# A change to a kernel

A Trainium2 kernel in raw Bass. Each change is traced through the code before it is run; then its result is given, and at the end why.

## The inputs

From the reference program:

~~~python
kernel_name = 'mk_early_fusion_d1_tok_img768_r4_4321bd'
~~~

The reference program's inputs, by name, type and shape:

~~~text
x: float32 [4, 3, 64, 64]
txt: float32 [4, 128, 192]
L0_tok_conv_w: float32 [192, 3, 4, 4]
L0_tok_conv_b: float32 [192]
L0_tok_k_w: float32 [96, 192]
L0_tok_k_b: float32 [96]
L0_tok_v_w: float32 [96, 192]
L0_tok_v_b: float32 [96]
L0_tok_q_w: float32 [96, 192]
L0_tok_q_b: float32 [96]
L0_tok_proj_w: float32 [192, 96]
L0_tok_proj_b: float32 [192]
L0_attn_Wqkv: float32 [192, 576]
L0_attn_bqkv: float32 [576]
L0_attn_Wb1: float32 [192, 128]
L0_attn_Wb2: float32 [128, 60]
L0_attn_temperature: float32 [1]
L0_attn_Wproj: float32 [192, 192]
L0_attn_bproj: float32 [192]
L0_attn_ln_w: float32 [192]
L0_attn_ln_b: float32 [192]
L0_attn_mn_w: float32 [16]
L0_attn_mn_b: float32 [16]
L0_ffn_router_w: float32 [8, 192]
L0_ffn_w1: float32 [8, 512, 192]
L0_ffn_w2: float32 [8, 192, 512]
~~~

## The kernel

This version passes the check below. Parts that the changes do not touch are left out, as marked.

~~~python
from contextlib import ExitStack
from math import log, prod
import concourse.bass as bass
from concourse import mybir
ALU = mybir.AluOpType
ACT = mybir.ActivationFunctionType
F32 = mybir.dt.float32
F16 = mybir.dt.float16
BF16 = mybir.dt.bfloat16
I32 = mybir.dt.int32
U32 = mybir.dt.uint32
AX_X = mybir.AxisListType.X
P = 128
B = 4
NI = 256
D = 192
DC = D // 2
KD = 96
NP1 = 3 * 4 * 4 + 1
CT = 3
T = B * CT
IT = NI // P
H = 12
DH = D // H
SLOT = 4 * DH
# ... lines 26 to 29 left out
FS = 4.0
HIDDEN = -1e30
VE = DH + 1
R = 128
# ... lines 34 to 54 left out
EPS = 1e-5
# ... lines 56 to 58 left out
def build(nc, A, x2_dram, y_dram, out):
    with ExitStack() as ctx:
        def sb(name, shape, dt=F32):
            return ctx.enter_context(nc.sbuf_tensor(name, shape, dt))
        def sem(name):
            return ctx.enter_context(nc.semaphore(name))
        bank = [ctx.enter_context(nc.psum_tensor(f"bank{i}", [P, 512], F32)) for i in range(8)]
        def parts_of(name, *shapes):
            sizes = [prod(s[1:]) for s in shapes]
            whole = places.setdefault(name, sb(name, [P, max_words[name]]) if name not in places else None)
            views, at_ = [], 0
            for shape, n in zip(shapes, sizes):
                view = whole[0:shape[0], at_:at_ + n]
                names = "abc"[:len(shape) - 1]
                if len(names) > 1:
                    view = view.rearrange("p (" + " ".join(names) + ") -> p " + " ".join(names), **dict(zip(names, shape[1:])))
                views.append(view)
                at_ += n
            assert at_ <= max_words[name]
            return views
        places = {}
        max_words = {"first_place": 2 * CT * D, "second_place": 2 * CT * D, "fourth_place": 2 * D, "third_place": 2 * (D + 2 * D + 3 * R + D)}
        wtok, btok, pjt = parts_of("first_place", (DC, 2, 3 * KD), (1, 3 * KD), (KD, D))
        (o,) = parts_of("first_place", (P, 2, CT * H * DH))
        o = o.rearrange("p b (h e) -> p b h e", e=DH)
        (bias_half,) = parts_of("first_place", (1, 3 * D))
        bias_half = bias_half.bitcast(F16).rearrange("p (v n) -> p v n", v=2)
        bq, pr = parts_of("second_place", (1, 3 * D), (P, T, 4 * H))
        (x2,) = parts_of("second_place", (P, 2, CT * D))
        x2 = x2.rearrange("p b (c d) -> p b c d", d=D)
        xn, eb, th, g1, g1T, xs = parts_of("third_place", (P, 2, D), (P, 2, 2 * D), (P, 2, R), (P, 2, R), (P, 2, P), (P, 2 * D))
        xs = xs.bitcast(F16).rearrange("p (b n) -> p b n", b=2)
        osq, keep, ls, ex, pb, tmp, selsum, tot, inc, sel2 = parts_of(
            "third_place", (P, 2, H * DH), (P, E, T), (P, T, E), (P, T, E), (P, T, E), (P, T, E), (P, T, E), (P, E, T), (P, E, T), (P, 2 * T * E))
        osq = osq.rearrange("p v (h e) -> p v h e", e=DH)
        sel2 = sel2.rearrange("p (k t e) -> p k t e", k=2, e=E)
        wv, pjb = parts_of("fourth_place", (NP1, D), (1, D))
        (passed,) = parts_of("fourth_place", (1, NSP, E))
        ident = sb("ident", [P, P])
        ident16 = sb("ident16", [P, P], F16)
        ident_b = sb("ident_b", [P, P], BF16)
        hidden = sb("hidden", [P, P], BF16)
        before = sb("before", [P, P])
        ones = sb("ones", [P, P])
        headmask = sb("headmask", [P, G, HG, VE])
# ... lines 104 to 109 left out
        cwb = sb("cwb", [DC, 2, NP1])
# ... lines 111 to 114 left out
        wq = at_half[:].rearrange("p v i g l -> p (v i g l)").bitcast(F32)[:, 0:2 * (3 * D + R + E)].rearrange("p (c n) -> p c n", c=2)
# ... lines 116 to 125 left out
        w_half = sb("w_half", [P, 2, 2, 3 * D + R + E], F16)
        lnw = sb("lnw", [P, 2])
        lnb = sb("lnb", [P, 2])
        wb2 = sb("wb2", [R, 4 * H])
        wp = sb("wp", [DC + 1, 2, D + E])
        mnw = sb("mnw", [DC, 1])
        mnb = sb("mnb", [DC, 1])
        bp = sb("bp", [DC + 1, D])
# ... lines 134 to 137 left out
        nwt = sb("nwt", [P, 6, CT * H])
# ... lines 139 to 142 left out
        qk = sb("qk", [P, T, 2 * H, 4, DH], F16)
# ... lines 144 to 148 left out
        wpT = [v[:].rearrange("p t h -> p (t h)")[0:DC, 0:2 * (DC + 1)].rearrange("p (k n) -> p k n", k=2) for v in (ga, gb)]
        v32 = sb("v32", [P, T * H, DH])
        vg = sb("vg", [P, T * H, 2, VE], F16)
        state = sb("state", [P, G * HG * VE])
        st_half = sb("st_half", [P, 2, 2, G * HG * VE], F16)
        den_sq = sb("den_sq", [P, 2, CT * H])
        den_eps = sb("den_eps", [P, 1])
        vmean = sb("vmean", [P, 2, H])
        oT = sb("oT", [DC + 1, CT, 2, P])
        xr = sb("xr", [P, 2 * CT, 2 * D], F16)
        wr = sb("wr", [DC, 2, E])
# ... lines 160 to 223 left out
        s_step = sem("step")
# ... lines 225 to 265 left out
        s_gated = sem("gated")
        s_vhigh_ready = sem("vhigh_ready")
        s_vg_ready = sem("vg_ready")
        s_t0_full = sem("t0_full")
        s_t0_free = sem("t0_free")
        s_t1_full = sem("t1_full")
        s_t1_free = sem("t1_free")
        s_at_mm = sem("at_mm")
        s_athigh_ready = sem("athigh_ready")
        s_atlow_ready = sem("atlow_ready")
        s_state_mm = sem("state_mm")
        s_state32 = sem("state32")
        s_sthigh_ready = sem("sthigh_ready")
        s_state_ready = sem("state_ready")
# ... lines 280 to 285 stand in the diff
        s_x2_ready = sem("x2_ready")
        s_last_oT_mm = sem("last_oT_mm")
        s_last_oT = sem("last_oT")
        s_last_proj = sem("last_proj")
        s_pair_proj = sem("pair_proj")
        s_r2_ready = sem("r2_ready")
        s_xhi_ready = sem("xhi_ready")
        s_xlo_ready = sem("xlo_ready")
        s_x2_stored = [sem(f"x2_stored{i}") for i in range(2)]
        s_w_loaded = [sem(f"w_loaded{i}") for i in range(2 * T // CT)]
        s_w_high = sem("w_high")
        s_w_low = sem("w_low")
        s_iota_ready = sem("iota_ready")
        s_ls_ready = sem("ls_ready")
# ... lines 300 to 331 left out
        PT = T - CT
# ... lines 333 to 339 left out
        use0, use1 = turns(4, PT), turns(5, PT - 2)
# ... lines 341 to 354 left out
        def twice(t, n):
            return eb[:, t % 2, n * D:(n + 1) * D].rearrange("p (h e) -> p h e", e=DH).unsqueeze(2).broadcast_to([P, H, 2, DH])
# ... lines 357 to 361 left out
        num = bank[6][:, 0:H * VE].rearrange("p (h e) -> p h e", e=VE)
        yt = [v[:, 0:T * D].rearrange("p (t d) -> p t d", t=T) for v in (v32[:].rearrange("p t e -> p (t e)"), late)]
        block = ctx.enter_context(nc.Block())
        @block.sync
        def _(sp):
# ... lines 367 to 382 left out
            for dst, src_ in ((wq[:, :, 0:3 * D + R], A["wq"]), (lnw[:], A["lnw"]), (lnb[:], A["lnb"]), (bq, A["bqkv"]),
                             (wb2[:], A["wb2"]), (wp[0:DC, :, 0:D], A["wp"]), (mnw[:], A["mnw"]), (mnb[:], A["mnb"]),
                             (bp[DC:DC + 1, :], A["bproj"]), (temp[:], A["temp"]), (wr[:], A["wr"])):
# ... lines 386 to 413 left out
        def _(pool):
# ... lines 415 to 419 left out
            pool.memset(ident[:], 0.0).then_inc(s_pool_step, 1)
# ... lines 421 to 425 left out
            pool.memset(ln_fs[:], log(FS)).then_inc(s_pool_step, 1)
            step[0] = 7
            pool.wait_ge(s_pool_step, 7)
            for m in (ident, ident16, ident_b):
# ... lines 430 to 435 left out
            link(pool.affine_select(out=headmask[:], in_=headmask[:], compare_op=ALU.is_ge, fill=0.0, base=0,
                                    pattern=[[0, G], [-SLOT, HG], [0, VE]], channel_multiplier=1))
            pool.affine_select(out=headmask[:], in_=headmask[:], compare_op=ALU.is_ge, fill=0.0, base=SLOT - 1,
                               pattern=[[0, G], [SLOT, HG], [0, VE]], channel_multiplier=-1).then_inc(s_const_ready, 1)
# ... lines 440 to 459 left out
            def gated_values(b):
                w = slice(b * CT * H, (b + 1) * CT * H)
                g_ = gate1[:].rearrange("p t h -> p (t h)")[:, w]
                pool.tensor_tensor(v32[:, w, :], v32[:, w, :], g_.unsqueeze(2).broadcast_to([P, CT * H, DH]), ALU.mult).then_inc(s_gated, 1)
            def values_low(b):
                w = slice(b * CT * H, (b + 1) * CT * H)
                pool.wait_ge(s_vhigh_ready, b + 1)
                pool.tensor_tensor(vg[:, w, 1, 0:DH], v32[:, w, :], vg[:, w, 0, 0:DH], ALU.subtract).then_inc(s_vg_ready, 1)
            def rows_low(b):
                pool.wait_ge(s_xhi_ready, 2 * (b + 1))
                xrow, xf = xr[:, b % 2 * CT:(b % 2 + 1) * CT, :], x2[:, b % 2, :, :]
                pool.tensor_tensor(xrow[:, :, P:2 * P], xf[:, :, 0:P], xrow[:, :, 0:P], ALU.subtract).then_inc(s_xlo_ready, 1)
                pool.tensor_tensor(xrow[:, :, P + D:2 * D], xf[:, :, P:D], xrow[:, :, 2 * P:P + D], ALU.subtract).then_inc(s_xlo_ready, 1)
# ... lines 473 to 478 stand in the diff
            pool.wait_ge(s_gated, 1)
            pool.wait_ge(s_vg_ready, 1)
            state_low(0)
            for t in range(1, T):
                if t < B:
                    pool.wait_ge(s_at_mm, 2 * t + 1)
                    gated_values(t)
# ... lines 486 to 491 stand in the diff
                    normed_heads(t // CT - 1)
                if t - 2 in rows_at:
                    pool.wait_ge(s_at_mm, 2 * t + 1)
                    rows_low(rows_at[t - 2])
            for b in range(1, B):
                rows_low(b)
            def gather(i):
                if i >= 4:
                    pool.wait_ge(s_xe_mm, i - 3)
                pool.indirect_dma_start(xg[:, i % 4, :], None, x2_dram, bass.IndirectOffsetOnAxis(ap=tok_row[:, i:i + 1], axis=0),
                                        bounds_check=NTOK - 1, oob_is_err=False).then_inc(s_gathered[i % 4], 16)
            def scatter(i):
                pool.wait_ge(s_y_ready, i + 1)
# ... lines 505 to 519 left out
        def _(pe):
# ... lines 521 to 557 left out
            def prob_t(b):
# ... lines 559 to 564 left out
                for n in range(IT):
                    for j in range(IT):
                        mm = pe.transpose(bank[2 + b % 2][:, j * NI + n * P:j * NI + (n + 1) * P], prob[:, b % 2, n, j * P:(j + 1) * P], ident[:])
# ... lines 568 to 588 left out
            for j in range(2):
                pe.matmul(bank[7][:, D:D + E], ones[0:DC, :], wr[:, j, :], start=(j == 0), stop=(j == 1))
# ... lines 591 to 595 left out
            for c in range(2):
                mm = pe.matmul(bank[7][DC:DC + 1, 0:D], mnb[:, 0:1], wp[0:DC, c, 0:D], start=(c == 0), stop=(c == 1))
# ... lines 598 to 607 left out
            for j in range(2):
                rows = DC + j
                for k in range(2):
                    c0 = (2 * j + k) * (DC + 1)
                    mm = pe.transpose(bank[7][0:DC, c0:c0 + rows], wp[0:rows, j, k * DC:(k + 1) * DC], ident[0:rows, 0:rows])
# ... lines 613 to 615 left out
            for j in range(2):
                rows = DC + j
# ... lines 618 to 630 left out
            def projected(out_, t, c0, c1):
                x_, w = xT[:, t % 2], w_half[:, :, :, c0:c1]
# ... lines 633 to 648 left out
            def values_hidden(t):
# ... lines 650 to 652 left out
                projected(bank[4 + t % 2][:, 0:D + R + E], t, 2 * D, 3 * D + R + E).then_inc(s_vb_mm, 1)
            def hidden_t(t):
# ... lines 655 to 657 left out
                pe.transpose(bank[6][:, 0:P], g1[:, t % 2, :], ident[:]).then_inc(s_gT_mm, 1)
# ... lines 659 to 690 left out
            def masked_scores(t, half):
# ... lines 692 to 697 left out
                for i in range(HG):
                    pe.matmul(bank[2 + 2 * half + i][:, 0:GB * P].rearrange("p (g l) -> p g l", g=GB), ident_b[:], hidden[:].unsqueeze(1).broadcast_to([P, GB, P]),
# ... lines 700 to 709 left out
            def state_step(t):
                b, c = divmod(t, CT)
                pe.wait_ge(s_vg_ready, b + 1)
                if t == 0:
                    pe.wait_ge(s_pr_ready, T)
                else:
                    pe.wait_ge(s_state32, b * 2 + c)
                for g in range(G):
                    for v in range(2):
                        mm = pe.matmul(bank[7][:, g * HG * VE:(g + 1) * HG * VE],
                                       qk[:, t, H + g * HG:H + (g + 1) * HG].rearrange("p h s e -> p (h s e)"),
                                       vg[:, t * H + g * HG:t * H + (g + 1) * HG, v, :],
                                       start=(c == 0 and g == 0 and v == 0), stop=(c == 1 and g == G - 1 and v == 1), skip_group_check=True)
                mm.then_inc(s_state_mm, 1)
            def state_numerators(t):
                b, c = divmod(t, CT)
                if t == 0:
# ... lines 727 to 732 stand in the diff
                        w = slice(g * HG * VE, (g + 1) * HG * VE)
                        for v in range(2):
                            mm = pe.matmul(num[:, g * HG:(g + 1) * HG, :], qT[:, t % 2, g * P:(g + 1) * P], st_half[:, (t - 1) % 2, v, w],
                                           start=(g == 0 and v == 0), stop=False, skip_group_check=True)
                    mm.then_inc(s_stnum_mm, 1)
            def numerators(t, half):
                c = t % CT
                for n in (2 * half, 2 * half + 1):
                    i, g0 = n % 2, n // 2 * GB
                    pe.wait_ge(s_atlow_ready, 4 * t + n + 1)
                    for g in range(g0, g0 + GB):
                        hh = g * HG + i
                        for a_, v in ((0, 0), (0, 1), (1, 0)):
                            mm = pe.matmul(num[:, hh, :], at_half[:, a_, i, g, :], vg[:, t * H + hh, v, :],
                                           start=(c == 0 and n == 0 and g == 0 and a_ == 0 and v == 0), stop=(n == 3 and g == G - 1 and a_ == 1), skip_group_check=True)
                    mm.then_inc(s_num_mm, 1)
            def outputs_t(t):
                b, c = divmod(t, CT)
                pe.wait_ge(s_t0_free, use0["o", t])
                pe.wait_ge(s_ohat_ready, b + 1)
                for j in range(2):
                    mm = pe.transpose(bank[0][0:DC, j * P:(j + 1) * P],
                                      o[:, b % 2, c * H:(c + 1) * H, :].rearrange("p h e -> p (h e)")[:, j * DC:(j + 1) * DC], ident[:])
                mm.then_inc(s_t0_full, 1)
            def project(t):
                pe.wait_ge(s_t0_free, use0["o", t] + 1)
                pe.wait_ge(s_t1_free, use1["o", t])
                if t == 0:
                    pe.wait_ge(s_wpr_ready, 2)
                for j in range(2):
                    mm = pe.matmul(bank[1][:, 0:D + E], oT[0:DC + j, t % 2, j, :], wp[0:DC + j, j, :], start=(j == 0), stop=(j == 1))
                mm.then_inc(s_t1_full, 1)
            masked_scores(0, 0)
            masked_scores(0, 1)
            heads_t(1)
            state_step(0)
            state_numerators(0)
            for t in range(T + 1):
                if t < T:
# ... lines 772 to 776 left out
                if t < T:
                    numerators(t, 1)
                if t + 1 < T:
                    masked_scores(t + 1, 1)
                if 0 <= t - 4 < PT:
                    outputs_t(t - 4)
                if 0 <= t - 5 < PT - 2:
                    project(t - 5)
                if t + 1 < T:
                    if (t + 1) % CT < 2:
                        state_step(t + 1)
                    state_numerators(t + 1)
            def last_outputs_t(i):
                mm = None
                for j in range(2):
                    c0 = i % 2 * 2 * P + j * P
                    mm = pe.transpose(bank[2 + i // 2][0:DC, c0:c0 + P],
                                      o[:, (B - 1) % 2, i * H:(i + 1) * H, :].rearrange("p h e -> p (h e)")[:, j * DC:(j + 1) * DC], ident[:])
                return mm
            def project_to(place, rows):
                mm = None
                for j in range(2):
                    mm = pe.matmul(place, rows[0:DC + j, j, :], wp[0:DC + j, j, :], start=(j == 0), stop=(j == 1))
                return mm
            def column(bk, n):
                return bank[bk][:, n * (D + E):(n + 1) * (D + E)]
            pe.wait_ge(s_atlow_ready, 4 * T)
            pe.wait_ge(s_t0_free, use0["o", PT - 1] + 1)
            project_to(column(5, 0), oT[:, (PT - 2) % 2])
            project_to(column(5, 1), oT[:, (PT - 1) % 2]).then_inc(s_pair_proj, 1)
            pe.wait_ge(s_ohat_ready, B)
            last_outputs_t(0)
            last_outputs_t(1).then_inc(s_last_oT_mm, 1)
            pe.wait_ge(s_last_oT, 1)
            project_to(column(4, 0), oT[:, 0])
            project_to(column(4, 1), oT[:, 1]).then_inc(s_last_proj, 1)
            pe.wait_ge(s_ohat_ready, B + 1)
# ... lines 814 to 910 left out
        def _(act):
            def weights_high(n):
                w, high, _low = staged(n)
                act.wait_ge(s_w_loaded[n], 16 * (2 if jobs[n][0] == "w1b" else 1))
                act.activation(high, w, ACT.Copy, scale=WS).then_inc(s_w_high, 1)
            for dst, src_ in ((wq[0:DC, 0, 3 * D + R:], A["wr"][:, 0, :]), (wq[DC:P, 0, 3 * D + R:], A["wr"][0:P - DC, 1, :]),
                              (wq[0:D - P, 1, 3 * D + R:], A["wr"][P - DC:DC, 1, :]), (wq[D - P:P, 1, 3 * D + R:], A["wr"][P - DC:DC, 1, :])):
                act.dma_start(dst, src_).then_inc(s_wr_loaded, 16)
            act.wait_ge(s_setup_mm, 2)
            act.activation(wv, bank[2][0:NP1, 0:D], ACT.Copy).then_inc(s_wv_ready, 1)
            for i in range(2):
                act.wait_ge(s_g_mm, i + 1)
                act.activation(gsb[:, i * 512:(i + 1) * 512], bank[7][0:NP1, :], ACT.Copy).then_inc(s_g_ready, 1)
# ... lines 924 to 927 left out
            for i in range(B):
                act.wait_ge(s_vp_mm, i + 1)
                act.activation(vs[:, i * IT:(i + 1) * IT, :].rearrange("p a d -> p (a d)"), bank[5 + i % 2][:, 0:IT * D], ACT.Copy).then_inc(s_vp_ready, 1)
# ... lines 931 to 938 left out
            def himg(b):
                act.wait_ge(s_himg_mm, b + 1)
                act.wait_ge(s_rinv_ready, b + 1)
                for n in range(IT):
                    i = b * IT + n
                    act.activation(h[:, b * CT + n, :], bank[5 + b % 2][:, n * D:(n + 1) * D], ACT.Copy, scale=rinv[:, i:i + 1]).then_inc(s_himg_ready, 1)
# ... lines 945 to 947 left out
            for b in range(B):
# ... lines 949 to 951 left out
                if b == 1:
                    act.wait_ge(s_wq_ready, 5)
                    act.activation(w_half[:, 0, :, :], wq, ACT.Copy).then_inc(s_wqhigh_ready, 1)
                    act.wait_ge(s_bq_ready, 1)
                    act.activation(bias_half[:, 0, :], bq, ACT.Copy).then_inc(s_wqhigh_ready, 1)
            act.wait_ge(s_wpT_mm, 2)
            for j in range(2):
                act.activation(wpT[j][:, :, 0:DC + j], bank[7][0:DC, 2 * j * (DC + 1):2 * (j + 1) * (DC + 1)].rearrange("p (k n) -> p k n", k=2)[:, :, 0:DC + j],
                               ACT.Copy).then_inc(s_wpT_ready, 1)
            act.wait_ge(s_wpr_mm, 1)
            for j in range(2):
                act.activation(wp[0:DC + j, j, D:D + E], bank[7][0:DC + j, 400 + j * E:400 + (j + 1) * E], ACT.Copy).then_inc(s_wpr_ready, 1)
            def x_high(t):
# ... lines 965 to 967 left out
                act.activation(xs[:, t % 2, 0:P], xn[:, t % 2, 0:P], ACT.Copy).then_inc(s_xhigh_ready, 1)
                act.activation(xs[:, t % 2, 2 * P:P + D], xn[:, t % 2, P:D], ACT.Copy).then_inc(s_xhigh_ready, 1)
            x_high(0)
            x_high(1)
            for t in range(T + 2):
                if t < T:
# ... lines 974 to 977 left out
                    act.activation(eb[:, t % 2, :], bank[2 + t % 2][:, 0:2 * D], ACT.Exp, bias=ln_fs[:, 0:1], scale=1.0 / FS).then_inc(s_exp_ready, 1)
# ... lines 979 to 983 left out
                    act.activation(th[:, t % 2, :], bank[4 + t % 2][:, D:D + R], ACT.Tanh, scale=sh[:, t:t + 1]).then_inc(s_tanh_ready, 1)
                    act.activation(v32[:, t * H:(t + 1) * H, :], bank[4 + t % 2][:, 0:D].rearrange("p (h e) -> p h e", e=DH), ACT.Copy,
                                   scale=1.0 / VS).then_inc(s_v_ready, 1)
                if 1 <= t <= T:
# ... lines 988 to 990 left out
                    act.activation(g1T[:, (t - 1) % 2, :], bank[6][:, 0:P], ACT.Copy).then_inc(s_gT_ready, 1)
                if t >= 2:
                    act.wait_ge(s_pr_mm, t - 1)
                    act.activation(pr[:, t - 2, :], bank[7][:, 0:4 * H], ACT.Copy, scale=sh[:, t - 2:t - 1]).then_inc(s_pr_ready, 1)
                if t < T:
# ... lines 996 to 998 left out
                    for n in range(2):
                        act.activation(half_of(t, n, 0), twice(t, n), ACT.Copy).then_inc(s_fhigh_ready, 1)
            def heads_t(t):
# ... lines 1002 to 1006 left out
                act.activation(qT[:, t % 2, :], bank[0][:, 0:G * P // 2].bitcast(F16), ACT.Copy).then_inc(s_t0_free, 1)
                act.wait_ge(s_t1_full, use1["tr", t] + 1)
                act.activation(kT[:, t % 2, :], bank[1][:, 0:G * P // 2].bitcast(F16), ACT.Copy).then_inc(s_t1_free, 1)
# ... lines 1010 to 1025 left out
            def values_high(b):
                act.wait_ge(s_gated, b + 1)
                act.activation(vg[:, b * CT * H:(b + 1) * CT * H, 0, 0:DH], v32[:, b * CT * H:(b + 1) * CT * H, :], ACT.Copy).then_inc(s_vhigh_ready, 1)
            def rows_high(b):
                act.wait_ge(s_r2_ready, (1, 2, 2, 3)[b])
                if b >= 2:
                    act.wait_ge(s_xlo_ready, 2 * (b - 1))
                for t in range(b * CT, (b + 1) * CT):
                    act.activation(x2[:, b % 2, t % CT, :], h[:, t, :], ACT.Identity, bias=nwt[:, 4, t:t + 1], scale=r2[:, t:t + 1]).then_inc(s_x2_ready, 1)
                act.wait_ge(s_x2_ready, (b + 1) * CT)
                if b >= 2:
                    act.wait_ge(s_x2_stored[b % 2], 16)
                xrow, xf = xr[:, b % 2 * CT:(b % 2 + 1) * CT, :], x2[:, b % 2, :, :]
                act.activation(xrow[:, :, 0:P], xf[:, :, 0:P], ACT.Copy).then_inc(s_xhi_ready, 1)
                act.activation(xrow[:, :, 2 * P:P + D], xf[:, :, P:D], ACT.Copy).then_inc(s_xhi_ready, 1)
            def head_outputs(t):
                b, c = divmod(t, CT)
# ... lines 1043 to 1048 stand in the diff
            def state_high(t):
                act.wait_ge(s_state32, st_count(t) + 1)
                act.activation(st_half[:, t % 2, 0, :], state[:], ACT.Copy).then_inc(s_sthigh_ready, 1)
            values_high(0)
            heads_t(1)
            state_high(0)
            for t in range(T + 1):
                if t + 1 < T:
                    scores_high(t + 1, 0)
                    scores_high(t + 1, 1)
                if t + 2 < T:
                    heads_t(t + 2)
                if t < T:
                    head_outputs(t)
# ... lines 1063 to 1065 left out
                if 0 <= t - 4 < PT:
                    act.wait_ge(s_t0_full, use0["o", t - 4] + 1)
                    act.activation(oT[0:DC, (t - 4) % 2, :, :].rearrange("p c n -> p (c n)"), bank[0][0:DC, 0:2 * P], ACT.Copy).then_inc(s_t0_free, 1)
# ... lines 1069 to 1077 left out
            for i, w in ((0, 4 * P), (1, 2 * P)):
                act.wait_ge(s_last_oT_mm, i + 1)
                act.activation(oT[0:DC, 2 * i:2 * i + w // (2 * P), :, :].rearrange("p b c n -> p (b c n)"), bank[2 + i][0:DC, 0:w], ACT.Copy).then_inc(s_last_oT, 1)
# ... lines 1081 to 1085 left out
            act.activation(xg.rearrange("p k (a n) -> p (k a) n", n=P), ident16[:].unsqueeze(1).broadcast_to([P, 4 * 2 * D // P, P]), ACT.Copy, scale=0.0).then_inc(s_xg_clear, 1)
            act.wait_ge(s_cole_ready, 1)
            act.activation(colb[:, :, 0, :], cole, ACT.Copy, scale=row1[:, 0:1]).then_inc(s_colb_ready, 1)
# ... lines 1089 to 1095 left out
            def high_t(i, k, first=False):
# ... lines 1097 to 1099 left out
                act.activation(actT[:, k, 0, :], bank[6][:, 0:FI // 2].bitcast(F16), ACT.Copy).then_inc(s_actT_high, 1)
# ... lines 1101 to 1110 left out
            for b in range(B):
                act.wait_ge(s_y_loaded[0][b], 16)
                for t in range(b * CT, (b + 1) * CT):
                    act.activation(yt[0][:, t, :], yt[0][:, t, :], ACT.Copy, scale=gate[:, 0, t:t + 1]).then_inc(s_first_scaled, 1)
        @block.vector
        def _(dve):
            step = [0]
            def link(ins):
                step[0] += 1
                ins.then_inc(s_step, 1)
                dve.wait_ge(s_step, step[0])
            def after(ins):
                step[0] += 1
                ins.then_inc(s_step, 1)
                return step[0]
            def rsqrt_steps(y, a, w, ready=None, sq=None):
                sq = nwt[:, 5, 0:w] if sq is None else sq
                yi = y.bitcast(I32)
                n = after(dve.tensor_scalar(yi, a.bitcast(I32), 1, None, ALU.logical_shift_right))
                yield
                dve.wait_ge(s_step, n)
                n = after(dve.tensor_scalar(yi, yi, -1.0, RSQRT_MAGIC, ALU.mult, ALU.add))
                for i in range(3):
                    yield
                    dve.wait_ge(s_step, n)
                    n = after(dve.tensor_tensor(sq, y, y, ALU.mult))
                    yield
                    dve.wait_ge(s_step, n)
                    n = after(dve.scalar_tensor_tensor(out=sq, in0=sq, scalar=-0.5, in1=a, op0=ALU.mult, op1=ALU.mult))
                    yield
                    dve.wait_ge(s_step, n)
# ... lines 1142 to 1144 left out
                    n = after(dve.scalar_tensor_tensor(out=y, in0=sq, scalar=1.5, in1=y, op0=ALU.add, op1=ALU.mult))
                yield
                dve.wait_ge(s_step, n)
            dve.memset(ones[:], 1.0).then_inc(s_ones_ready, 1)
            dve.memset(w_half[D - P:D - P + 2, 1, 1, 3 * D:3 * D + R + E], 0.0).then_inc(s_ones_ready, 1)
            dve.memset(xT[D - P:D - P + 2, :, 3, :], 1.0).then_inc(s_ones_ready, 1)
            dve.memset(oT[DC:DC + 1, :, :, :], 1.0).then_inc(s_ones_ready, 1)
            link(dve.memset(vg[:, :, 0, DH:VE], 1.0))
            link(dve.memset(vg[:, :, 1, DH:VE], 0.0))
            link(dve.memset(den_eps[:], EPS ** 0.5 * 1e-6 * FS ** 2))
# ... lines 1155 to 1158 left out
            def weights_low(n, halves=(0, 1)):
                dve.wait_ge(s_w_high, n + 1)
                for half in halves:
                    w, high, low = staged(n, half)
                    ins = dve.scalar_tensor_tensor(out=low, in0=w, scalar=WS, in1=high, op0=ALU.mult, op1=ALU.subtract)
# ... lines 1164 to 1173 left out
            def centred(values, mean, ready):
                heads = values.rearrange("p (h e) -> p h e", e=DH)
                link(dve.tensor_reduce(mean, heads, AX_X, ALU.add))
                dve.scalar_tensor_tensor(out=heads, in0=mean.unsqueeze(2).broadcast_to([values.shape[0], H, DH]), scalar=-1.0 / DH,
                                         in1=heads, op0=ALU.mult, op1=ALU.add).then_inc(ready, 1)
            def biases():
# ... lines 1180 to 1182 left out
                dve.tensor_tensor(wp[DC:DC + 1, 1, 0:D], bank[7][DC:DC + 1, 0:D], bp[DC:DC + 1, :], ALU.add).then_inc(s_wp_ready, 1)
                n = after(dve.tensor_tensor(bq[:, 0:512], bank[4][0:1, 0:512], bq[:, 0:512], ALU.add))
                n = after(dve.tensor_tensor(bq[:, 512:3 * D], bank[7][0:1, 0:3 * D - 512], bq[:, 512:3 * D], ALU.add))
                dve.wait_ge(s_step, n)
                for w, scale in ((slice(0, 2 * D), FS), (slice(2 * D, 3 * D), VS)):
                    n = after(dve.tensor_scalar(bq[:, w], bq[:, w], scale, None, ALU.mult))
                n = after(dve.tensor_scalar(htemp[:], temp[:], 0.1, 2.0, ALU.max, ALU.min))
                dve.wait_ge(s_step, n)
                centred(bq[:, 2 * D:3 * D], vmean[0:1, 0, :], s_bq_ready)
                dve.wait_ge(s_wr_loaded, 16 * 4)
                sums = bank[7][:, D:D + E].unsqueeze(1).broadcast_to([P, 2, E])
                wrows = wq[:, :, 3 * D + R:]
                n = after(dve.scalar_tensor_tensor(out=wrows, in0=sums, scalar=-1.0 / D, in1=wrows, op0=ALU.mult, op1=ALU.add))
                dve.scalar_tensor_tensor(out=wr[:], in0=sums[0:DC], scalar=-1.0 / D, in1=wr[:], op0=ALU.mult, op1=ALU.add).then_inc(s_wr_ready, 1)
                dve.wait_ge(s_step, n)
                dve.tensor_scalar(wrows, wrows, RS, None, ALU.mult).then_inc(s_wq_ready, 1)
                n = after(dve.tensor_scalar(htemp[:], htemp[:], 0.5, None, ALU.mult))
            def weight_scales():
                for c in range(2):
                    n = after(dve.tensor_scalar(wq[:, c, 2 * D:3 * D], wq[:, c, 2 * D:3 * D], lnw[:, c:c + 1], VS, ALU.mult, ALU.mult))
                    dve.tensor_scalar(wq[:, c, 0:2 * D], wq[:, c, 0:2 * D], lnw[:, c:c + 1], FS, ALU.mult, ALU.mult).then_inc(s_wq_ready, 1)
                    dve.tensor_scalar(wp[0:DC, c, 0:D], wp[0:DC, c, 0:D], mnw[:, 0:1], None, ALU.mult).then_inc(s_wp_ready, 1)
                    dve.wait_ge(s_step, n)
# ... lines 1206 to 1209 left out
            def two_norms(t0, t1):
                n = t1 - t0
                a, r = nwt[:, 0, 0:2 * n], nwt[:, 1, 0:2 * n]
                link(dve.tensor_scalar(a[:, 0:n], mv[:, t0:t1, 1], EPS, None, ALU.add))
                link(dve.scalar_tensor_tensor(out=a[:, n:2 * n], in0=a[:, 0:n], scalar=EPS, in1=mv[:, t0:t1, 1], op0=ALU.mult, op1=ALU.add))
# ... lines 1215 to 1272 left out
            for t in range(T):
# ... lines 1274 to 1278 left out
                link(dve.tensor_scalar(eb[:, t % 2, :], eb[:, t % 2, :], FS, None, ALU.min))
# ... lines 1280 to 1283 left out
                dve.tensor_scalar(raw[:, t, :], bank[4 + t % 2][:, D + R:D + R + E], std[:, t:t + 1], 1.0 / RS, ALU.mult, ALU.mult)
                if t >= 2:
                    dve.wait_ge(s_gT_mm, t - 1)
                dve.scalar_tensor_tensor(out=g1[:, t % 2, :], in0=th[:, t % 2, :], scalar=1.0, in1=bank[4 + t % 2][:, D:D + R],
# ... lines 1288 to 1310 left out
            dve.wait_ge(s_gate_tanh, 2)
            link(dve.tensor_scalar(gate1[:], gate1[:], 0.5, 1.5, ALU.mult, ALU.add))
            first = slice(0, CT * H)
            dve.tensor_tensor(v32[:, first, :], v32[:, first, :], gate1[:].rearrange("p t h -> p (t h)")[:, first].unsqueeze(2).broadcast_to([P, CT * H, DH]),
                              ALU.mult).then_inc(s_gated, 1)
            def second_norm(b0, b1):
                ts = slice(b0 * CT, b1 * CT)
                n_ = (b1 - b0) * CT
                va, r, nm = nwt[:, 2, 0:n_], r2[:, ts], nwt[:, 4, ts]
                n = after(dve.tensor_scalar(va, mv[:, ts, 1], EPS, None, ALU.add))
                yield
                dve.wait_ge(s_step, n)
                yield from rsqrt_steps(r, va, n_, sq=nwt[:, 2, T:T + n_])
# ... lines 1324 to 1336 stand in the diff
                if b < B - 1:
                    if b:
                        dve.wait_ge(s_ohat_ready, b)
                    for _ in rsqrt_steps(r, va, CT * H, s_rstd_ready):
                        yield
                    return
                if c0 == 0:
                    dve.wait_ge(s_ohat_ready, b)
                yield from rsqrt_steps(r, va, (c1 - c0) * H)
                dve.tensor_tensor(ob, ob, r.unsqueeze(2).broadcast_to([P, (c1 - c0) * H, DH]), ALU.mult).then_inc(s_ohat_ready, 1)
            def tile_sum(tt):
                u = use1["o", tt]
                dve.wait_ge(s_t1_full, u + 1)
                dve.tensor_tensor(hr[:, tt, :], bank[1][:, 0:D + E], hr[:, tt, :], ALU.add).then_inc(s_t1_free, 1)
                yield
                dve.wait_ge(s_t1_free, u + 1)
                n = after(dve.bn_stats(stat[:, tt, :], h[:, tt, :]))
                yield
                dve.wait_ge(s_step, n)
                n = after(dve.bn_aggr(mv[:, tt, :], stat[:, tt, :]))
                yield
                dve.wait_ge(s_step, n)
            def go_on(chain):
                next(chain, None)
            def finish(chain):
                for _ in chain:
                    pass
            def state_product(t):
# ... lines 1365 to 1368 left out
                dve.tensor_tensor(state[:], bank[7][:, 0:H * VE],
# ... lines 1370 to 1373 left out
            dve.tensor_tensor(vg[:, first, 1, 0:DH], v32[:, first, :], vg[:, first, 0, 0:DH], ALU.subtract).then_inc(s_vg_ready, 1)
# ... lines 1375 to 1378 left out
            def pair_sum():
                ts = slice(PT - 2, PT)
                dve.wait_ge(s_pair_proj, 1)
                n = after(dve.tensor_tensor(hr[:, ts, :], bank[5][:, 0:2 * (D + E)].rearrange("p (t d) -> p t d", t=2), hr[:, ts, :], ALU.add))
                yield
                dve.wait_ge(s_step, n)
                for t in range(PT - 2, PT):
                    n = after(dve.bn_stats(stat[:, t, :], h[:, t, :]))
                    yield
                dve.wait_ge(s_step, n)
                for t in range(PT - 2, PT):
                    n = after(dve.bn_aggr(mv[:, t, :], stat[:, t, :]))
                yield
                dve.wait_ge(s_step, n)
            chain = iter(())
            for t in range(T):
                if t and t % CT == 0:
                    chain = head_norm(t // CT - 1)
                if t in rows_at:
                    chain = second_norm(rows_at[t], rows_at[t] + 1)
                go_on(chain)
                if t + 1 < T:
                    for n in range(2):
                        scores_low(t + 1, n)
                        go_on(chain)
# ... lines 1404 to 1410 stand in the diff
                    if (t + 1) % CT < 2:
                        state_product(t + 1)
                        go_on(chain)
# ... lines 1414 to 1419 stand in the diff
                    finish(chain)
                if t == 1:
                    dve.memset(keep, 1.0)
                    dve.wait_ge(s_iota_ready, 5)
                    for k in range(WIN // 2):
                        n_const = after(dve.memset(pow8[:].rearrange("p (a k) -> p a k", a=2)[:, :, k], float(8 ** k)))
                    dve.wait_ge(s_step, n_const)
                    link(dve.memset(keep[:, :, 0:1], 0.0))
            def bt(v, n=E):
                return v.unsqueeze(2).broadcast_to([P, T, n])
            def be(v):
                return v.unsqueeze(1).broadcast_to([P, T, E])
            def pair_rows():
                yield from pair_sum()
                yield from second_norm(1, B - 1)
            head_var(T - 1)
            rows = pair_rows()
# ... lines 1437 to 1439 left out
            n_last = after(dve.tensor_tensor(hr[:, PT:T - 1, :], bank[4][:, 0:2 * width].rearrange("p (t d) -> p t d", t=2), hr[:, PT:T - 1, :], ALU.add))
            go_on(rows)
            dve.wait_ge(s_step, n_last)
            for t in range(PT, T - 1):
# ... lines 1444 to 1449 left out
            def first_of(eq, dst):
                n = after(dve.tensor_tensor(eq, eq, be(iota_e[:]), ALU.mult))
                yield
                dve.wait_ge(s_step, n)
                n = after(dve.tensor_reduce(mx, eq, AX_X, ALU.min))
                yield
                dve.wait_ge(s_step, n)
                n = after(dve.tensor_tensor(dst, be(iota_e[:]), bt(mx), ALU.is_equal))
                yield
                dve.wait_ge(s_step, n)
            def selection():
                n = after(dve.tensor_reduce(mx, raw, AX_X, ALU.max))
                yield
                dve.wait_ge(s_step, n)
                n = after(dve.tensor_tensor(ls, raw, bt(mx), ALU.subtract))
                yield
                dve.wait_ge(s_step, n)
                n = after(dve.tensor_scalar(tmp, ls, 0.0, None, ALU.is_equal))
                yield
                dve.wait_ge(s_step, n)
                yield from first_of(tmp, sel[:, 0, :, :])
                n = after(dve.scalar_tensor_tensor(out=pb, in0=sel[:, 0, :, :], scalar=-1e30, in1=ls, op0=ALU.mult, op1=ALU.add))
                yield
                dve.wait_ge(s_step, n)
                n = after(dve.tensor_reduce(mx, pb, AX_X, ALU.max))
                yield
                dve.wait_ge(s_step, n)
                n = after(dve.tensor_tensor(tmp, pb, bt(mx), ALU.is_equal))
                yield
                dve.wait_ge(s_step, n)
                yield from first_of(tmp, sel[:, 1, :, :])
                dve.tensor_tensor(selsum, sel[:, 0, :, :], sel[:, 1, :, :], ALU.add).then_inc(s_sel_ready, 1)
            def last_rows():
                n = after(dve.bn_stats(stat[:, T - 1, :], h[:, T - 1, :]))
                yield
                dve.wait_ge(s_step, n)
                for t in range(PT, T):
                    n = after(dve.bn_aggr(mv[:, t, :], stat[:, t, :]))
                yield
                dve.wait_ge(s_step, n)
                yield from second_norm(B - 1, B)
# ... lines 1491 to 1498 left out
            n_tiles = after(dve.tensor_scalar(cnti[:], inc[:, :, T - 1], float(P - 1), None, ALU.add))
            n_before = after(dve.tensor_tensor(tot, inc, tot, ALU.subtract))
            dve.wait_ge(s_step, n_tiles)
            n_tiles = after(dve.tensor_scalar(cnti[:], cnti[:], 7, None, ALU.logical_shift_right))
            dve.wait_ge(s_step, n_before)
            n_before = after(dve.tensor_tensor(tmp, bank[0][:, 0:T * E].rearrange("p (t e) -> p t e", e=E), tot.rearrange("p e t -> p t e"), ALU.add))
            dve.wait_ge(s_step, n_tiles)
# ... lines 1506 to 1510 left out
            link(dve.tensor_tensor(sel2, sel[:], tmp.unsqueeze(1).broadcast_to(both), ALU.mult))
# ... lines 1512 to 1517 left out
            dve.tensor_tensor(cole, iota_p[:, 0:NSP].unsqueeze(1).broadcast_to([P, 2 * T, NSP]),
                              slotf[:, 0, :].unsqueeze(2).broadcast_to([P, 2 * T, NSP]), ALU.is_equal).then_inc(s_cole_ready, 1)
            for n in range(2 * T // E):
                dve.tensor_tensor(cola[:, n * E:(n + 1) * E, :], iota_p16[:].unsqueeze(1).broadcast_to([P, E, P]),
                                  slotf[:, 1, n * E:(n + 1) * E].unsqueeze(2).broadcast_to([P, E, P]), ALU.is_equal).then_inc(s_onehot_ready, 1)
                if n == 0:
                    dve.wait_ge(s_cole_ready, 1)
                    dve.tensor_tensor(colb[:, :, 1, :], cole, choice1[:].unsqueeze(2).broadcast_to([P, 2 * T, NSP]), ALU.mult).then_inc(s_colb_ready, 1)
            link(dve.tensor_tensor(passed, cnt[0:1, 1, :].unsqueeze(1).broadcast_to([1, NSP, E]),
                                   iota_p[0:1, 0:NSP].unsqueeze(2).broadcast_to([1, NSP, E]), ALU.is_le))
# ... lines 1528 to 1538 left out
            for n, i in enumerate(WINDOWS):
                ins = dve.tensor_tensor(packf[:, n, :], expf[:, i:i + WIN], pow8[:], ALU.mult)
# ... lines 1541 to 1615 left out
def kernel(**inputs):
# ... lines 1617 to 1621 left out
    two = lambda w: np.ascontiguousarray(w.reshape(2, DC, -1).transpose(1, 0, 2))
# ... lines 1623 to 1626 left out
    wb2 = a["L0_attn_Wb2"].reshape(R, H, 5)
    lay = {
# ... lines 1629 to 1642 left out
        "mnw": np.tile(a["L0_attn_mn_w"], DC // DH)[:, None],
        "mnb": np.tile(a["L0_attn_mn_b"], DC // DH)[:, None],
        "bproj": a["L0_attn_bproj"][None],
        "temp": np.broadcast_to(a["L0_attn_temperature"][None], (P, 1)),
# ... lines 1647 to 1660 left out
~~~

## The check

Each version is built for the chip and then run in the instruction-level simulator with its race detector on. The run must end, and the outputs must be finite and agree with the reference within bounds. A version can fail by a data race, a semaphore race, a deadlock, NaN or inf, wrong values, a read of memory that it has not written, or a refusal by the build. The simulator fills memory that was never written with NaN and refuses most reads of bytes that still belong to an earlier tile. The race detector takes semaphore waits and drains, with what follows from them, as order. Queue order serves between TensorE's matmuls and transposes, except in the row-tile case below; on another engine it does not order a compute instruction's write after an earlier compute instruction's read, whatever the distance. It also counts as data races, when nothing orders them, two engines on one PSUM bank and 32-partition quadrant, reads included; two matmuls from different row tiles of one tiling mode into one bank and quadrant; and two Pool instructions in which different Q7 cores both read or both write the same 16 partitions, the cores being counted from each operand's start partition. A wait on an engine's compute instruction covers its earlier compute instructions. Most reads of SBUF or PSUM bytes last written under another tensor's name are refused, padding included.

## Change 1, to the kernel above

~~~diff
--- before.py
+++ after.py
@@ -280,6 +280,8 @@
         s_stnum_mm = sem("stnum_mm")
         s_num_mm = sem("num_mm")
         s_o_ready = sem("o_ready")
+        s_osq_ready = sem("osq_ready")
+        s_den_ready = sem("den_ready")
         s_var_ready = sem("var_ready")
         s_ohat_ready = sem("ohat_ready")
         s_rstd_ready = sem("rstd_ready")
@@ -473,6 +475,13 @@
             def state_low(t):
                 pool.wait_ge(s_sthigh_ready, st_count(t) + 1)
                 pool.tensor_tensor(st_half[:, t % 2, 1, :], state[:], st_half[:, t % 2, 0, :], ALU.subtract).then_inc(s_state_ready, 1)
+            def squares(t):
+                b, c = divmod(t, CT)
+                pool.wait_ge(s_o_ready, t + 1)
+                if t >= 2:
+                    pool.wait_ge(s_var_ready, t - 1)
+                ot = o[:, b % 2, c * H:(c + 1) * H, :]
+                pool.tensor_tensor(osq[:, t % 2], ot, ot, ALU.mult).then_inc(s_osq_ready, 1)
             def normed_heads(b):
                 pool.wait_ge(s_rstd_ready, b + 1)
                 pool.tensor_tensor(o[:, b % 2], o[:, b % 2], nwt[:, 1, :].unsqueeze(2).broadcast_to([P, CT * H, DH]), ALU.mult).then_inc(s_ohat_ready, 1)
@@ -486,6 +495,8 @@
                 if t % CT == 2 and t // CT + 1 < B:
                     pool.wait_ge(s_at_mm, 2 * t + 1)
                     values_low(t // CT + 1)
+                if t <= PT:
+                    squares(t - 1)
                 if t % CT < 2:
                     state_low(t)
                 if t % CT == 0:
@@ -727,6 +738,7 @@
                     pe.wait_ge(s_gT_ready, T)
                 else:
                     pe.wait_ge(s_o_ready, t)
+                    pe.wait_ge(s_den_ready, min(t, PT))
                 if c:
                     pe.wait_ge(s_state_ready, 2 * b + c)
                     for g in range(G):
@@ -1043,6 +1055,9 @@
                 act.wait_ge(s_num_mm, 4 * (t + 1))
                 if t >= 2:
                     act.wait_ge(s_var_ready, t - 1)
+                if b < B - 1:
+                    act.activation(o[:, b % 2, c * H:(c + 1) * H, :], num[:, :, 0:DH], ACT.Copy).then_inc(s_o_ready, 1)
+                    return
                 act.activation(osq[:, t % 2], num[:, :, 0:DH], ACT.Square)
                 act.activation(o[:, b % 2, c * H:(c + 1) * H, :], num[:, :, 0:DH], ACT.Copy)
                 act.activation(den_sq[:, b % 2, c * H:(c + 1) * H], num[:, :, DH], ACT.Square, bias=den_eps[:, 0:1], scale=EPS ** 0.5).then_inc(s_o_ready, 1)
@@ -1324,13 +1339,25 @@
                 dve.scalar_tensor_tensor(out=nm, in0=mv[:, ts, 0], scalar=-1.0, in1=r, op0=ALU.mult, op1=ALU.mult).then_inc(s_r2_ready, 1)
             def head_var(t):
                 b, c = divmod(t, CT)
-                dve.wait_ge(s_o_ready, t + 1)
+                if b < B - 1:
+                    dve.wait_ge(s_osq_ready, t + 1)
+                else:
+                    dve.wait_ge(s_o_ready, t + 1)
                 dve.tensor_reduce(nwt[:, 3 * (b % 2), c * H:(c + 1) * H], osq[:, t % 2], AX_X, ALU.add).then_inc(s_var_ready, 1)
+            def denominators(t):
+                b, c = divmod(t, CT)
+                dve.wait_ge(s_num_mm, 4 * (t + 1))
+                dve.tensor_scalar(den_sq[:, b % 2, c * H:(c + 1) * H], num[:, :, DH], EPS ** 0.5, EPS ** 0.5 * 1e-6 * FS ** 2, ALU.mult, ALU.add).then_inc(s_den_ready, 1)
             def head_norm(b, c0=0, c1=CT):
                 w = slice(c0 * H, c1 * H)
                 ob = o[:, b % 2, w, :]
                 va, r = nwt[:, 3 * (b % 2), w], nwt[:, 1, w]
                 dve.wait_ge(s_var_ready, b * CT + c1)
+                if b < B - 1:
+                    dve.wait_ge(s_den_ready, (b + 1) * CT)
+                    n = after(dve.tensor_tensor(den_sq[:, b % 2, w], den_sq[:, b % 2, w], den_sq[:, b % 2, w], ALU.mult))
+                    yield
+                    dve.wait_ge(s_step, n)
                 n = after(dve.scalar_tensor_tensor(out=va, in0=va, scalar=1.0 / DH, in1=den_sq[:, b % 2, w], op0=ALU.mult, op1=ALU.add))
                 yield
                 dve.wait_ge(s_step, n)
@@ -1404,7 +1431,10 @@
                 if t in low_at:
                     weights_low(low_at[t])
                 if t + 1 < T:
-                    head_var(t)
+                    if t < PT:
+                        denominators(t)
+                    else:
+                        head_var(t)
                     if t == T - 2:
                         chain = head_norm(B - 1, 0, CT - 1)
                     go_on(chain)
@@ -1414,6 +1444,8 @@
                     for n in range(2, 4):
                         scores_low(t + 1, n)
                         go_on(chain)
+                    if t < PT:
+                        head_var(t)
                 if t >= 5:
                     together(tile_sum(t - 5), chain)
                 if t != T - 2:
~~~

### Trace

**Step 1, hunks in order.**
- Two semaphores are added, `s_osq_ready` and `s_den_ready`.
- Pool gets `squares(t)`. It waits on `s_o_ready` and `s_var_ready`, reads `o`, writes `osq[:, t % 2]` and increments `s_osq_ready`.
- The Pool loop calls `squares(t - 1)` for t <= PT, before `state_low` and `normed_heads`.
- PE `state_numerators(t)` additionally waits for `s_den_ready >= min(t, PT)`.
- ACT `head_outputs(t)` for b < 3 only copies the heads of `num` (bank 6) into `o`.
- DVE `head_var` waits on `s_osq_ready` for b < 3. The new `denominators(t)` reads `num[:, :, DH]` (bank 6), writes `den_sq` and increments `s_den_ready`. `head_norm` squares `den_sq` first and so gains one yield.
- The DVE loop puts `denominators(t)` where `head_var(t)` stood for t < 9.
- For t < 9, `head_var(t)` moves behind `scores_low(t + 1, 2..3)`.

**Step 2, operands and values.** Here T = 12, CT = 3, PT = 9, H = 12, DH = 16 and VE = 17. `squares` takes [P, 12, 16] on both sides, all in SBUF, so Pool touches no PSUM. Each Q7 core stays on its own partitions. `denominators` has one PSUM input and an SBUF output [P, 12], which is legal for VectorE. ACT formerly produced (sqrt(EPS)·den + EPS**0.5 * 1e-6 * FS**2) squared. DVE now forms the same inner term, and `head_norm` squares it after waiting `s_den_ready >= 3(b + 1)`. The values agree.

**Step 3, new names and slot reuse.** `osq` in `third_place` is written by Pool before `head_var` reads it, and `s_osq_ready >= t + 1` covers that read. Rewriting slot t % 2 waits for `s_var_ready >= t - 1`, which is `head_var(t - 2)`. At t = 9, ACT writes `osq[:, 1]` after `s_var_ready >= 8`, so `head_var(7)` has read it; its completion also implies `squares(7)`, the last Pool write to that slot. `den_sq` at b = 2 reuses the slot of b = 0. `head_norm(0)` runs on DVE and is waited through `s_step` before `denominators(6)`. These close.

**Step 4, does PE overwrite bank 6 too early?** `state_numerators(1)` waits for `s_o_ready >= 1` and `s_den_ready >= 1`. At t = 5 both bounds are 5. At t = 11 they are 11 and 9, and tiles 9 and 10 have their denominators on ACT under `s_o_ready`. Both readers have therefore finished before each new tile's matmuls start in bank 6.

**Step 5, are the two readers of bank 6 ordered between themselves?** For t = 0, ACT runs `act.wait_ge(s_num_mm, 4 * (t + 1))`, then `act.activation(o[...], num[:, :, 0:DH], ACT.Copy)`. DVE runs `dve.wait_ge(s_num_mm, 4 * (t + 1))`, then `dve.tensor_scalar(den_sq[...], num[:, :, DH], ...)`. Both are released by the same value, 4. Both read bank 6 on all 128 partitions, hence all four quadrants.

The Trainium skill's PSUM page states that two engines on one bank and quadrant collide even when both only read, and even on disjoint columns. The check counts the same thing as a race.

**Step 6, could an indirect wait order them?** In ACT iteration 0 the order is `scores_high(1, 0)`, `scores_high(1, 1)`, `heads_t(2)`, `head_outputs(0)`. DVE's `scores_low(1, 0)` and `scores_low(1, 1)` precede `denominators(0)`. They can depend at most on ACT's scores work, which comes before `head_outputs(0)`, so they do not show the copy finished.

In the other direction, ACT's `s_var_ready` wait starts only at t = 2 and asks for `head_var(t - 2)`, earlier than `denominators(t)`. `s_den_ready` is waited on by PE in `state_numerators(t + 1)` and by DVE itself, never by ACT before this copy. The old code read the denominator on ACT, on the same queue as the copy, and DVE never touched bank 6 here. `s_o_ready` used to hold `head_var`, and the new reader does not take that wait.

The bodies of `scores_low`, and the ACT lines after `head_outputs`, are left out. `weights_low(low_at[t])` could link some trips through `s_w_high`. There are 2·T/CT = 8 staged jobs against nine trips, and no printed line ties each trip. The pair is unordered on the printed lines.

**Step 7, do Pool and DVE still progress around the head norm?** Pool iteration 3 runs `squares(2)`, `state_low(3)`, then `normed_heads(0)`, which waits `s_rstd_ready >= 1`. `squares(3)` comes only in Pool iteration 4.

DVE iteration 3 sets `chain = head_norm(0)` and advances it by `go_on`: one at the start, two after `scores_low(4, 0..1)`, one after `denominators(3)`, one after `state_product(4)` (4 % 3 = 1), and two after `scores_low(4, 2..3)`. That makes seven.

**Step 8, how far do seven advances reach?** Yield 1 follows the new squaring and yield 2 follows `va`. Yield 3 follows the shift. Yields 4 to 6 lie in the first of three Newton rounds, and yield 7 opens the second. The line that increments `s_rstd_ready` is left out, but a finished result cannot exist before the third round.

Then `head_var(3)` runs before `finish(chain)` and waits `s_osq_ready >= 4`. Pool can supply only 3 until `s_rstd_ready` rises. DVE holds the rest of the chain behind that wait, so the two engines block each other. This is a second fault, at tile 3. The old `head_var(3)` needed only ACT's `s_o_ready`.

**Step 9, weighing.** The bank 6 read pair appears at tile 0, before any stall, and no printed wait orders it on any schedule. The Pool and DVE cycle comes at tile 3. A detector that reports as instructions execute should meet the ACT/DVE conflict on bank 6 first. If it spared two reads or reported only after the run ended, the visible result would be the deadlock. The forecast is a data race between `head_outputs(0)` and `denominators(0)`.

Verdict before the run: it fails with a data race (chance of passing: 3 in 100).

### Result

The version failed with a data race.

~~~text
PsumBankConflict: PSUM bank conflict (core 0): Activation READ(bank6) and the earlier DVE READ(bank6) both use PSUM bank 6, partitions 0-31, and nothing orders them: the earlier instruction is DVE instruction #232 and engine Activation is only synchronized with DVE instructions through #229.
Prior Instruction I-5315 : DVE TensorScalarPtr wait:S[num_mm]>=4 out=[dt.float32@den_sq_set:[[72, 128], [1, 12]]] in=[dt.float32@bank6_set+16:[[512, 128], [17, 12]], 0.0031622776601683794, 0.000000050596442562694066] op0=AluOpType.mult reverse0=False op1=AluOpType.add reverse1=False apply_transpose=False is_tensor_scalar_addr=False is_scalar_tensor_tensor=False is_tensor_tensor_scan=False negate_second_output=False  update:S[den_ready]++1
Current Instruction I-4471 : ACT Activation wait:S[num_mm]>=4 out=[dt.float32@first_place_set:[[1152, 128], [1, 192]]] in=[dt.float32@bank6_set:[[512, 128], [17, 12], [1, 16]], 0, 1, 0] func=ActivationFunctionType.Copy  update:S[o_ready]++1
~~~

## Trying a fix

Steps 5 and 6 found this: Activation I-4471 and DVE I-5315 are tile 0's two bank 6 reads, DVE #232 beyond #229. `denominators(t)` needs the `s_o_ready` wait; PE then orders the next copy. Steps 7 and 8 found the stall, so `head_var(t)` moves behind `finish(chain)`.

~~~diff
--- before.py
+++ after.py
@@ -1347,5 +1347,5 @@
             def denominators(t):
                 b, c = divmod(t, CT)
-                dve.wait_ge(s_num_mm, 4 * (t + 1))
+                dve.wait_ge(s_o_ready, t + 1)
                 dve.tensor_scalar(den_sq[:, b % 2, c * H:(c + 1) * H], num[:, :, DH], EPS ** 0.5, EPS ** 0.5 * 1e-6 * FS ** 2, ALU.mult, ALU.add).then_inc(s_den_ready, 1)
             def head_norm(b, c0=0, c1=CT):
@@ -1445,10 +1445,10 @@
                         scores_low(t + 1, n)
                         go_on(chain)
-                    if t < PT:
-                        head_var(t)
                 if t >= 5:
                     together(tile_sum(t - 5), chain)
                 if t != T - 2:
                     finish(chain)
+                if t < PT:
+                    head_var(t)
                 if t == 1:
                     dve.memset(keep, 1.0)
~~~

The copy now precedes the denominator read, and `s_den_ready` holds PE before the next tile, so bank 6 has one reader at a time. Finishing the chain first raises `s_rstd_ready` before DVE waits for Pool's next `squares`. The `s_var_ready` counts stay. The later `head_var` could close another wait cycle through left-out lines, but `tile_sum(t - 5)` does not need it on the printed ones. A pass is likely. Chance of passing: 85 in 100.

The patched version passed the check.

The pass confirms the two hunks together; neither ran alone, so the stall named in steps 7 and 8 is not shown by a run, and its cure rests on the left-out line that increments `s_rstd_ready`. The patched version was not run on a chip. It cures the fault and keeps the squares on Pool and the denominators on DVE. It gives up the overlap of ACT's copy with the denominator read, and `head_var(t)` now also follows `tile_sum(t - 5)`.

## Why change 1 failed

The deciding rule is stated by the check and by the Trainium skill's PSUM page: two engines on one bank and 32-partition quadrant must be ordered, reads and disjoint columns included.

Before the change ACT made all three reads of `num` in one queue, and DVE took only the SBUF results after `s_o_ready`.

A chip would be harmed too whenever the reads overlap: that page measures ScalarE-read with VectorE-read raising `PSUM_COLLISION` on 20/20 executes, mostly with wrong data. This kernel on a chip is not run.

The trace in hindsight. The forecast was right. Step 5 decided it, and step 6 found no indirect order on the printed lines. Step 6 left a doubt over the left-out body of `scores_low` and over `weights_low`; the message settles it for t = 0.

Steps 7 and 8 named a second fault, a Pool/DVE cycle. The recount holds: seven advances reach only the second Newton round, while `head_var(3)` needs `s_osq_ready` = 4 and Pool stops at 3 in `normed_heads(0)`.

To carry over. When part of a PSUM read moves to another engine, check that a wait, direct or through another engine, orders the two readers wherever they share a bank and quadrant; a shared wait on the producing matmul alone releases both and orders neither after the other. When a wait that stands ahead of unfinished work is turned to another engine, check whether that engine first needs that work.
